# A change to a kernel

A Trainium2 kernel in raw Bass. Each change is traced through the code before it is run; then its result is given, and at the end why.

## The inputs

From the reference program:

~~~python
kernel_name = 'mk_vit_tower_d4_tok_img768_r4_236d19'
~~~

The reference program's inputs, by name, type and shape:

~~~text
x: float32 [16, 3, 96, 96]
L0_tok_W: float32 [768, 192]
L0_tok_b: float32 [192]
L0_attn_w_qkv: float32 [576, 192]
L0_attn_b_qkv: float32 [576]
L0_attn_w_proj: float32 [192, 192]
L0_attn_b_proj: float32 [192]
L0_ffn_w_gate: float32 [192, 16]
L0_ffn_expert_bias: float32 [16]
L0_ffn_wg: float32 [16, 192, 384]
L0_ffn_wu: float32 [16, 192, 384]
L0_ffn_wd: float32 [16, 384, 192]
L0_ffn_swg: float32 [192, 384]
L0_ffn_swu: float32 [192, 384]
L0_ffn_swd: float32 [384, 192]
L1_attn_Wq: float32 [192, 192]
L1_attn_bq: float32 [192]
L1_attn_Wk: float32 [192, 192]
L1_attn_bk: float32 [192]
L1_attn_Wv: float32 [192, 192]
L1_attn_bv: float32 [192]
L1_ffn_wq: float32 [192, 192]
L1_ffn_bq: float32 [192]
L1_ffn_wk: float32 [192, 192]
L1_ffn_bk: float32 [192]
L1_ffn_wv: float32 [192, 192]
L1_ffn_bv: float32 [192]
L1_ffn_wo: float32 [192, 192]
L1_ffn_bo: float32 [192]
L1_ffn_ln1_g: float32 [192]
L1_ffn_ln1_b: float32 [192]
L1_ffn_ln2_g: float32 [192]
L1_ffn_ln2_b: float32 [192]
L1_ffn_fc1_w: float32 [768, 192]
L1_ffn_fc1_b: float32 [768]
L1_ffn_fc2_w: float32 [192, 768]
L1_ffn_fc2_b: float32 [192]
L1_ffn_r_ln_g: float32 [192]
L1_ffn_r_ln_b: float32 [192]
L1_ffn_r_in_w: float32 [128, 192]
L1_ffn_r_in_b: float32 [128]
L1_ffn_r_o1_w: float32 [128, 256]
L1_ffn_r_o1_b: float32 [128]
L1_ffn_r_o2_w: float32 [64, 128]
L1_ffn_r_o2_b: float32 [64]
L1_ffn_r_o3_w: float32 [4, 64]
L1_ffn_r_o3_b: float32 [4]
L1_ffn_lra_down: float32 [3, 64, 192]
L1_ffn_lra_up: float32 [3, 192, 64]
L2_attn_A: float32 [192, 16]
L2_attn_W_delta: float32 [192, 192]
L2_attn_delta_bias: float32 [192]
L2_attn_W_B: float32 [3072, 192]
L2_attn_W_C: float32 [3072, 192]
L2_ffn_Wg: float32 [128, 192]
L2_ffn_e_bias: float32 [128]
L2_ffn_W_gate_up: float32 [128, 192, 928]
L2_ffn_W_down: float32 [128, 464, 192]
L2_ffn_Wsg: float32 [192, 928]
L2_ffn_Wsu: float32 [192, 928]
L2_ffn_Wsd: float32 [928, 192]
L3_attn_W_qkv: float32 [192, 576]
L3_attn_b_qkv: float32 [576]
L3_attn_W_proj: float32 [192, 192]
L3_attn_b_proj: float32 [192]
L3_ffn_gate_w: float32 [192, 16]
L3_ffn_gate_b: float32 [16]
L3_ffn_fc1_w: float32 [16, 192, 384]
L3_ffn_fc1_b: float32 [16, 384]
L3_ffn_ln_w: float32 [16, 384]
L3_ffn_ln_b: float32 [16, 384]
L3_ffn_fc2_w: float32 [16, 384, 192]
L3_ffn_fc2_b: float32 [16, 192]
~~~

## The kernel

This version passes the check below. Parts that the changes do not touch are left out, as marked.

~~~python
from contextlib import ExitStack
import numpy as np
import concourse.bass as bass
from concourse import mybir
F32 = mybir.dt.float32
F32R = mybir.dt.float32r
U32 = mybir.dt.uint32
ALU = mybir.AluOpType
ACT = mybir.ActivationFunctionType
AX = mybir.AxisListType
IMAGES, SEQ, DIM = 16, 36, 192
TOKENS = IMAGES * SEQ
Q = 96
HALF = TOKENS // 2
# ... lines 15 to 21 left out
STATES = 16
SCAN_TILES = 24
# ... lines 24 to 64 left out
        self.nc, self.dram, self.of_layer = nc, dram, []
        self.h = ctx.enter_context(nc.sbuf_tensor("h", [Q, 2, TOKENS], F32))
        self.x_full = ctx.enter_context(nc.sbuf_tensor("xn", [128, 2, TOKENS], F32))
        self.xn = self.x_full[0:Q, :, :]
        self.psum = ctx.enter_context(nc.psum_tensor("bank", [128, 8 * 512], F32))
        self.bank = [self.psum[:, 512 * i:512 * i + 512] for i in range(8)]
        self.loaded = {g: ctx.enter_context(nc.semaphore(f"loaded_{g}")) for g in GROUPS}
        self.zero = ctx.enter_context(nc.sbuf_tensor("zero", [128, ZEROS * DIM], F32))
# ... lines 73 to 85 left out
    def pair(self, i):
        return cols(self.psum[:, 1024 * i:1024 * i + 1024], 2)
    def sem(self, name):
        s = self.nc.alloc_semaphore(name)
        self.of_layer.append(s)
        return s
    def load_table(self, func):
        at = self.table_loads
# ... lines 94 to 99 left out
def cols(ap, n):
    return ap.rearrange("p (n m) -> p n m", n=n)
def spread(ap, axis, n):
    a = ap.unsqueeze(axis)
    shape = list(a.shape)
    shape[axis] = n
    return a.broadcast_to(shape)
def chained(eng, sem):
    count = [0]
    def link(ins):
        count[0] += 1
        ins.then_inc(sem, 1)
        eng.wait_ge(sem, count[0])
    return link
def load_all(T):
    nc = T.nc
    with ExitStack() as ctx:
# ... lines 117 to 120 left out
        block = ctx.enter_context(nc.Block())
        W = cols(T.p["tokW"], PATCH_K)
        @block.sync
        def _(sp):
            sp.dma_start(T.packed["tok"][:, :], T.dram["tok"]).then_inc(T.loaded["tok"], 16)
            sp.dma_start(wtok[:, 0:3, :], T.dram["patches"][:, 0:3, :]).then_inc(patches_in, 16)
            sp.dma_start(wtok[:, 3:6, :], T.dram["patches"][:, 3:6, :]).then_inc(patches_in, 16)
            for g in GROUPS:
                if g != "tok":
                    sp.dma_start(T.packed[g][:, :], T.dram[g]).then_inc(T.loaded[g], 16)
            sp.wait_ge(zero_ready, 1)
            for k, m in MOE.items():
                for r in range(0, m["rows"] // 128, ZEROS):
                    n = min(ZEROS, m["rows"] // 128 - r)
                    sp.dma_start(T.rows[k][128 * r:128 * (r + n), :].rearrange("(p a) d -> p (a d)", p=128),
                                 T.zero[:, 0:n * DIM]).then_inc(T.zeroed, 16)
            sp.wait_ge(T.loaded["const"], 16)
        @block.vector
        def _(dve):
            dve.memset(T.zero[:, :], 0.0).then_inc(zero_ready, 1)
            dve.memset(T.x_full[Q:128, :, :], 0.0)
        @block.tensor
        def _(pe):
            pe.wait_ge(T.loaded["tok"], 16)
            pe.wait_ge(patches_in, 32)
            for u in range(4):
                m, s = u // 2, HALF * (u % 2)
                for k in range(PATCH_K):
                    mm = pe.matmul(T.bank[u][0:Q, 0:HALF], W[:, k, Q * m:Q * m + Q], wtok[:, k, s:s + HALF],
                                   start=(k == 0), stop=(k == PATCH_K - 1))
                mm.then_inc(products, 1)
        @block.scalar
        def _(act):
            for u in range(4):
                m, s = u // 2, HALF * (u % 2)
                act.wait_ge(products, u + 1)
                act.activation(T.h[:, m, s:s + HALF], T.bank[u][0:Q, 0:HALF], ACT.Identity,
                               bias=T.p["tokb"][:, m:m + 1])
def wake(T, bank, n):
    for _ in range(n):
        T.nc.tensor.matmul(bank[:, :], T.p["ones"], T.packed["const"][:, 0:512], start=True, stop=True)
def layer_norm(T, name, x, out, meanwhile=None, on_pool=None, affine=(), func=None):
# ... lines 163 to 179 left out
        block = ctx.enter_context(nc.Block())
        if meanwhile:
            @block.sync
            def _(sp):
                meanwhile(sp)
        if on_pool:
            @block.gpsimd
            def _(pool):
                on_pool(pool)
# ... lines 189 to 249 left out
def linear(T, name, outs, terms, lhsT, rhs, by_act=None, by_dve=None, size=Q, after=None, on_pool=None):
# ... lines 251 to 258 left out
        block = ctx.enter_context(nc.Block())
        @block.tensor
        def _(pe):
            for u, (m, at) in enumerate(units):
                if u >= 8:
                    if on_act[u - 8]:
                        pe.wait_ge(act_took, sum(on_act[:u - 7]))
                    else:
                        pe.wait_ge(dve_took, u - 7 - sum(on_act[:u - 7]))
                for k in range(terms):
                    mm = pe.matmul(T.bank[u % 8][0:sizes[m], 0:HALF], lhsT(m, k), rhs(k, at),
                                   start=(k == 0), stop=(k == terms - 1))
                mm.then_inc(products, 1)
        @block.scalar
        def _(act):
            for u, (m, at) in enumerate(units):
                if on_act[u]:
                    act.wait_ge(products, u + 1)
                    by_act(m, at, T.bank[u % 8][0:sizes[m], 0:HALF]).then_inc(act_took, 1)
        @block.vector
        def _(dve):
            for u, (m, at) in enumerate(units):
                if not on_act[u]:
                    dve.wait_ge(products, u + 1)
                    by_dve(m, at, T.bank[u % 8][0:sizes[m], 0:HALF]).then_inc(dve_took, 1)
        if after or on_pool:
            @block.gpsimd
            def _(pool):
                if on_pool:
                    on_pool(pool)
                if after:
                    for u, (m, at) in enumerate(units):
                        pool.wait_ge(dve_took, u + 1)
                        after(m, at)
def values_by_token(T, name, x, w, v, group, bias=None, clear=None):
    nc = T.nc
    units = TOKENS // group // 2
    with ExitStack() as ctx:
        products = T.sem(f"{name}_products")
        taken = T.sem(f"{name}_taken")
        cleared = T.sem(f"{name}_cleared")
        block = ctx.enter_context(nc.Block())
        if clear is not None:
            @block.gpsimd
            def _(pool):
                pool.memset(clear, 0.0).then_inc(cleared, 1)
        @block.tensor
        def _(pe):
            for u in range(units):
                if u >= 8:
                    pe.wait_ge(taken, u - 7)
                for j in range(2):
                    at = group * (2 * u + j)
                    for c in range(2):
                        mm = pe.matmul(T.bank[u % 8][0:group, DIM * j:DIM * j + DIM], x[:, c, at:at + group], w[:, c, :],
                                       start=(c == 0), stop=(c == 1))
                mm.then_inc(products, 1)
        @block.vector
        def _(dve):
            if clear is not None:
                dve.wait_ge(cleared, 1)
            for u in range(units):
                dve.wait_ge(products, u + 1)
                got = cols(T.bank[u % 8][0:group, 0:2 * DIM], 2)
                if bias is None:
                    dve.tensor_copy(v[:, 2 * u:2 * u + 2, :], got).then_inc(taken, 1)
                else:
                    dve.tensor_tensor(v[:, 2 * u:2 * u + 2, :], got, spread(bias, 1, 2), ALU.add).then_inc(taken, 1)
def wide_attention(T, name, qk, v, softmax_scale, linear_scale, take):
    nc = T.nc
    per = PAIRS // 2
    with ExitStack() as ctx:
# ... lines 331 to 334 left out
        sem = lambda what: T.sem(f"{name}_{what}")
        scored, lowered, exps, probs, turned, turned_in, summed = map(
            sem, ("scored", "lowered", "exps", "probs", "turned", "turned_in", "summed"))
        step = sem("dve_step")
        block = ctx.enter_context(nc.Block())
# ... lines 340 to 392 left out
        def _(act):
            if softmax_scale:
                for g in range(2):
                    part = sm[:, per * g:per * g + per, :]
                    act.wait_ge(lowered, g + 1)
                    act.activation(part, part, ACT.Exp, scale=softmax_scale).then_inc(exps, 1)
                for g in range(2):
                    act.wait_ge(turned, g + 1)
                    act.copy(probs_t[:, per * g:per * g + per, :], cols(T.bank[2 + g][0:PAIR, 0:PAIR * per], per))\
                        .then_inc(turned_in, 1)
def head_attention(T, name, qk, v, vb, att, sparse):
# ... lines 404 to 409 left out
    with ExitStack() as ctx:
        def sb(what, shape, dt=F32):
            return ctx.enter_context(nc.sbuf_tensor(f"{name}_{what}", shape, dt))
        sem = lambda what: T.sem(f"{name}_{what}")
# ... lines 414 to 422 left out
        spread_q, scored, sc_in, lowered, exps, probs, turned, cleared, pt_in, pv, pv_out, mixed, step = map(
            sem, ("spread_q", "scored", "sc_in", "lowered", "exps", "probs", "turned", "cleared", "pt_in", "pv",
                  "pv_out", "mixed", "dve_step"))
        block = ctx.enter_context(nc.Block())
        @block.gpsimd
        def _(pool):
            pool.memset(pt[:, :, :], 0.0).then_inc(cleared, 1)
# ... lines 430 to 565 left out
def biased(T, out, bias, func=ACT.Identity):
    def take(m, at, psum):
        return T.nc.scalar.activation(out[:, m, at], psum, func, bias=bias[:, m:m + 1])
    return take
def layer0_attention(T):
    nc, p = T.nc, T.p
    with ExitStack() as ctx:
# ... lines 573 to 576 left out
        linear(T, "a0_qk_proj", 4, 2, lambda m, k: w[:, k, Q * m:Q * m + Q], lambda k, at: T.x_full[:, k, at],
               by_act=biased(T, qk, p["l0qkvb"]))
# ... lines 579 to 582 left out
        w2 = cols(p["l0proj"], 2)
# ... lines 584 to 596 left out
def layer1_block(T):
    nc, p = T.nc, T.p
    with ExitStack() as outer:
# ... lines 600 to 606 left out
        with ExitStack() as ctx:
            def sb(what, shape):
                return ctx.enter_context(nc.sbuf_tensor(f"b1_{what}", shape, F32))
# ... lines 610 to 619 left out
            linear(T, "b1_rin", 1, 2, lambda m, k: win[:, k, :], lambda k, at: yr[:, k, at],
                   by_act=biased(T, e, p["rinb"], ACT.Gelu), size=128)
            summed = T.sem("b1_summed")
            with nc.Block() as block:
                @block.vector
                def _(dve):
                    ev = e[:, 0, :].rearrange("p (b t) -> p b t", b=IMAGES)
                    dve.tensor_reduce(g[:, :], ev[:, :, 1:SEQ], AX.X, ALU.add).then_inc(summed, 1)
                    dve.wait_ge(summed, 1)
                    dve.tensor_scalar(gb[:, 0, :].rearrange("p (b t) -> p b t", b=IMAGES), spread(g[:, :], 2, SEQ),
                                      1.0 / (SEQ - 1), None, ALU.mult)
            wo1 = cols(p["ro1"], 2)
            linear(T, "b1_ro1", 1, 2, lambda m, k: wo1[:, k, :], lambda k, at: (e if k == 0 else gb)[:, 0, at],
                   by_act=biased(T, h1, p["ro1b"], ACT.Gelu), size=128)
            linear(T, "b1_ro2", 1, 1, lambda m, k: p["ro2"], lambda k, at: h1[:, 0, at],
                   by_act=biased(T, h2, p["ro2b"], ACT.Gelu), size=64)
# ... lines 636 to 640 left out
                def _(dve):
                    for b in range(2):
                        dve.tensor_tensor(bits[:, b, :], lg[:, 2 * b + 1, :], lg[:, 2 * b, :], ALU.is_gt)\
                            .then_inc(chosen, 1)
                    dve.wait_ge(chosen, 2)
                    for b in range(2):
                        dve.memset(bits[:, b, :].rearrange("p (b t) -> p b t", b=IMAGES)[:, :, 0:1], 1.0)
        with ExitStack() as ctx:
            def sb(what, shape):
                return ctx.enter_context(nc.sbuf_tensor(f"b1_{what}", shape, F32))
# ... lines 651 to 659 left out
            linear(T, "b1_wo", 2, 2, lambda m, k: wo[:, k, Q * m:Q * m + Q], lambda k, at: att[:, k, at],
                   by_dve=lambda m, at, psum: nc.vector.scalar_tensor_tensor(
                       res[:, m, at], psum, p["mob"][:, m:m + 1], bits[0:Q, 0, at], ALU.add, ALU.mult),
                   after=add_unit(T, res, x))
        with ExitStack() as ctx:
            def sb(what, shape):
                return ctx.enter_context(nc.sbuf_tensor(f"b1_{what}", shape, F32))
# ... lines 667 to 679 left out
            w1, w2 = cols(T.full["fc1"], 2), cols(p["fc2"], 6)
            linear(T, "b1_fc1", 6, 2, lambda m, k: w1[:, k, 128 * m:128 * m + 128], lambda k, at: xf[:, k, at],
                   by_act=biased(T, mid, p["fc1b"], ACT.Gelu), size=128)
            linear(T, "b1_fc2", 2, 6, lambda m, k: w2[:, k, Q * m:Q * m + Q], lambda k, at: mid[:, k, at],
                   by_dve=lambda m, at, psum: nc.vector.scalar_tensor_tensor(
                       ff[:, m, at], psum, p["fc2b"][:, m:m + 1], bits[0:Q, 1, at], ALU.add, ALU.mult),
                   after=add_unit(T, res, ff))
        with ExitStack() as ctx:
            def sb(what, shape):
                return ctx.enter_context(nc.sbuf_tensor(f"b1_{what}", shape, F32))
            d01 = sb("d01", [128, TOKENS])
            d2 = sb("d2", [64, TOKENS])
            def take_down(m, at, psum):
                out, chosen = ((d01, sel[:, 0, :]), (d2, sel[0:64, 1, :]))[m]
                return nc.vector.tensor_tensor(out[:, at], psum, chosen[:, at], ALU.mult)
            down = cols(p["ldown"], 2)
            linear(T, "b1_down", 2, 2, lambda m, k: down[:, k, 128 * m:min(128 * m + 128, DIM)], lambda k, at: res[:, k, at],
                   by_dve=take_down, size=[128, 64],
                   on_pool=lambda pool: pool.tensor_tensor(T.h[:, :, :], T.h[:, :, :], res[:, :, :], ALU.add))
            linear(T, "b1_up", 2, 2, lambda m, k: (p["lup01"] if k == 0 else p["lup2"])[:, Q * m:Q * m + Q],
                   lambda k, at: (d01 if k == 0 else d2)[:, at],
                   by_dve=lambda m, at, psum: nc.vector.tensor_tensor(T.h[:, m, at], T.h[:, m, at], psum, ALU.add))
def add_unit(T, out, x):
    def add(m, at):
        return T.nc.gpsimd.tensor_tensor(out[:, m, at], out[:, m, at], x[:, m, at], ALU.add)
# ... lines 705 to 784 stand in the diff
                rest = of(t)
                first, last = (t == 2, t == n_tiles - 1) if rest else (t == 0, t == n_tiles - 2)
# ... lines 787 to 797 stand in the diff
                if t + 1 < n_tiles:
                    pe.wait_ge(low, t + 2)
                    pe.wait_ge(b_out, t + 1)
                    project(t + 1, 0, b_made)
# ... lines 802 to 807 stand in the diff
            pe.wait_ge(y_out, 2)
            for s in range(2):
                at = slice(HALF * s, HALF * s + HALF)
                pe.matmul(T.bank[s][0:Q, 0:HALF], p["ident"][:, 0:Q], y_wide[:, at], start=True, stop=True)
                pe.matmul(T.bank[2 + s][0:Q, 0:HALF], p["wide2h"], y_wide[:, at], start=True, stop=False)
                mm = pe.matmul(T.bank[2 + s][0:Q, 0:HALF], p["rest2h"], y_rest[:, at], start=False, stop=True)
                mm.then_inc(y_laid, 1)
# ... lines 815 to 873 stand in the diff
            for s in range(2):
                dve.wait_ge(y_laid, s + 1)
                for c in range(2):
                    at = slice(HALF * s, HALF * s + HALF)
                    dve.tensor_tensor(T.h[:, c, at], T.h[:, c, at], T.bank[2 * c + s][0:Q, 0:HALF], ALU.add)
def experts(T, key):
    nc, m = T.nc, MOE[key]
    K, B, N = m["top"], m["blocks"], m["width"] // m["chunks"]
    C = m["chunks"] * m["shared"]
    with ExitStack() as ctx:
        def sb(what, shape, dt=F32):
            return ctx.enter_context(nc.sbuf_tensor(f"{key}_{what}", shape, dt))
# ... lines 886 to 890 left out
        xt = sb("xt", [TILE, TILES, DIM])
        scattered = [T.sem(f"{key}_scattered{i}") for i in range(2)]
        with ExitStack() as inner:
            first, second = T.dram[f"{key}s1"], T.dram[f"{key}s2"]
            s1 = inner.enter_context(nc.sbuf_tensor(f"{key}_s1", [128, first.shape[1]], F32))
            s2 = inner.enter_context(nc.sbuf_tensor(f"{key}_s2", list(second.shape), F32))
            def meanwhile(sp):
                sp.dma_start(s1[0:Q, :], first).then_inc(shared_in, 16)
                sp.dma_start(s2[:, :], second).then_inc(shared_in, 16)
                sp.wait_ge(T.loaded[f"{key}a"], 16)
                sp.wait_ge(T.zeroed, 16 * sum(-(-x["rows"] // (128 * ZEROS)) for x in MOE.values()))
                sp.wait_ge(shared_in, 32)
# ... lines 903 to 907 left out
def route(T, key, weight, slot, fetch, plan, s1, s2, xt, scattered):
    nc, p, m = T.nc, T.p, MOE[key]
    E, K, B, R, CAP = m["experts"], m["top"], m["blocks"], m["block"], m["cap"]
    N = m["width"] // m["chunks"]
    C = m["chunks"] * m["shared"]
# ... lines 913 to 919 left out
    with ExitStack() as ctx:
        def sb(what, shape, dt=F32):
            return ctx.enter_context(nc.sbuf_tensor(f"{key}_{what}", shape, dt))
        sem = lambda what: T.sem(f"{key}_{what}")
# ... lines 924 to 928 left out
        before = sb("before_tile", [TILE, TILES + 1, E])
# ... lines 930 to 934 left out
        count, over, nblk, first, last = sb("count", [128, 1]), sb("over", [128, TILES]), sb("nblk", [128, 1]), sb("first", [128, 1]), sb("last", [128, 1])
        member, member2 = sb("member", [128, B]), sb("member2", [128, B])
        start_row = sb("start_row", [TILE, E])
        hid = sb("s_hid", [N, C, TOKENS])
        upv = sb("s_up", [N, C, TOKENS]) if not normed else sb("s_xc", [N, C, TOKENS])
        if normed:
            stat_s, eps = sb("s_stat", [N, 2, HALF]), sb("s_eps", [128, 1])
            mean_made, mean_in, centred, squared, var_made, dev_in, inverted, scaled, eps_set = map(
                sem, ("s_mean_made", "s_mean_in", "s_centred", "s_squared", "s_var_made", "s_dev_in", "s_inverted",
                      "s_scaled", "s_eps_set"))
        (x_turned, xt_in, logits_made, scored, soft, masked, located, counted, blocks_known, starts_made, members,
         planned, step, s_made, s_out, s_hidden, s_down, slots_known) = map(
            sem, ("x_turned", "xt_in", "logits_made", "scored", "soft", "masked", "located", "counted", "blocks_known",
                  "starts_made", "members", "planned", "dve_step", "s_made", "s_out", "s_hidden", "s_down",
                  "slots_known"))
# ... lines 950 to 956 stand in the diff
            for g in range(2):
                for j in range(HT):
                    i = HT * g + j
                    for c in range(2):
                        mm = pe.matmul(T.bank[g][0:TILE, E * j:E * j + E], T.xn[:, c, TILE * i:TILE * i + TILE],
                                       w[:, c, :], start=(c == 0), stop=(c == 1))
                mm.then_inc(logits_made, 1)
            for i in range(TILES):
                for c in range(2):
                    mm = pe.transpose(T.bank[5 + i // 2][0:TILE, DIM * (i % 2) + Q * c:DIM * (i % 2) + Q * c + Q],
                                      T.xn[:, c, TILE * i:TILE * i + TILE], p["ident"][0:Q, 0:Q])
# ... lines 968 to 1034 left out
        def _(act):
# ... lines 1036 to 1056 left out
            if normed:
# ... lines 1058 to 1068 left out
                for s in range(2):
                    at = slice(HALF * s, HALF * s + HALF)
                    act.wait_ge(scaled, s + 1)
                    for f in range(C):
                        gain = C * DIM + C + f
                        ins = act.activation(upv[:, f, at], hid[:, f, at], ACT.Identity, scale=s2[:, gain:gain + 1],
                                             bias=s2[:, gain + C:gain + C + 1])
# ... lines 1076 to 1100 left out
        def _(dve):
# ... lines 1102 to 1194 left out
            if normed:
                for s in range(2):
                    dve.wait_ge(dev_in, s + 1)
                    dve.reciprocal(stat_s[:, s, :], stat_s[:, s, :]).then_inc(inverted, 1)
# ... lines 1199 to 1207 left out
def scatter(pool, rows, xt, slot, k, scattered):
    for i in range(TILES):
        pool.indirect_dma_start(rows[:, :], bass.IndirectOffsetOnAxis(ap=slot[:, k, i:i + 1], axis=0),
                                xt[:, i, :], None).then_inc(scattered, 16)
def run_blocks(T, key, rows, plan, xt_rows, slot, scattered):
    nc, p, m = T.nc, T.p, MOE[key]
    B, R, I, C, K, group = m["blocks"], m["block"], m["width"], m["chunks"], m["top"], m["group"]
    N = I // C
    normed = key == "L3"
    w1_d, w2_d = T.dram[f"{key}w1"], T.dram[f"{key}w2"]
    W1, W2 = w1_d.shape[2], w2_d.shape[2]
    EXPERTS = w1_d.shape[0]
    product = [T.bank[2 * j] for j in range(STEP)]
    other = [T.bank[2 * j + 1] for j in range(STEP)]
    with ExitStack() as ctx:
        def sb(what, shape, n=STEP):
# ... lines 1224 to 1230 stand in the diff
            eps = ctx.enter_context(nc.sbuf_tensor(f"{key}_eps", [128, 1], F32))
        loaded = [sem(f"loaded{j}") for j in range(BUFS)]
        stored = [sem(f"stored{j}") for j in range(STEP)]
        turned, xt_in, gate, up, acted, hidden, down, y_in = map(
            sem, ("turned", "xtb_in", "gate", "up", "acted", "hidden", "down", "y_in"))
        means, centred, squared, variances, deviated, inverted, scaled, pool_seen, eps_set = map(
# ... lines 1237 to 1239 left out
        block = ctx.enter_context(nc.Block())
# ... lines 1241 to 1252 left out
        def _(sp):
            sp.sem_inc(down, BUFS)
            def step(r, q, s):
                for j in range(STEP):
                    b = q * STEP + j
                    e = sp.value_load(plan[0:1, bass.ds(b, 1)], min_val=0, max_val=EXPERTS - 1)
                    sp.wait_ge(down, b + 1)
                    sp.dma_start(w1[s + j][0:Q, :], w1_d[bass.ds(e, 1), :, :].rearrange("e p n -> (e p) n"))\
                        .then_inc(loaded[s + j], 16)
                    sp.dma_start(w2[s + j][:, :], w2_d[bass.ds(e, 1), :, :].rearrange("e p n -> (e p) n"))\
                        .then_inc(loaded[s + j], 16)
                    if normed:
                        sp.dma_start(yb2[s + j][:, :], T.dram["L3b2"][bass.ds(e, 1), :]).then_inc(loaded[s + j], 16)
                sp.wait_ge(scattered[0], 16 * (K - 1) * TILES)
                sp.wait_ge(scattered[1], 16 * TILES)
                for j in range(STEP):
                    sp.dma_start(xr[s + j][:, :], rows[bass.ds((q * STEP + j) * R, R), :]).then_inc(loaded[s + j], 16)
            steps_in_use(sp, step)
        @block.tensor
        def _(pe):
# ... lines 1273 to 1275 left out
            pe.wait_ge(padded, STEP + BUFS)
            def step(r, q, s):
                for j in range(STEP):
                    pe.wait_ge(loaded[s + j], r * loads + loads)
# ... lines 1280 to 1294 left out
                if normed:
                    for j in range(STEP):
                        pe.wait_ge(acted, q * STEP + j + 1)
                        for f in range(C):
                            mm = pe.matmul(other[j][0:N, 0:R], p["mean384"], hid[j][:, f, :],
                                           start=(f == 0), stop=(f == C - 1))
                        mm.then_inc(means, 1)
                    for j in range(STEP):
                        pe.wait_ge(squared, q * STEP + j + 1)
                        for f in range(C):
                            mm = pe.matmul(other[j][0:N, R:2 * R], p["mean384"], sq[j][:, f, :],
                                           start=(f == 0), stop=(f == C - 1))
                        mm.then_inc(variances, 1)
# ... lines 1308 to 1314 stand in the diff
                        mm = pe.matmul(product[j][0:R, 0:DIM], act_out[j][:, f, :], w[:, f, :],
                                       start=(f == 0 and not normed), stop=(f == C - 1))
                    mm.then_inc(down, 1)
            steps_in_use(pe, step)
        @block.scalar
        def _(act):
# ... lines 1321 to 1324 left out
            def step(r, q, s):
                for j in range(STEP):
                    act.wait_ge(gate, q * STEP + j + 1)
                    got = cols(product[j][0:N, 0:C * R], C)
                    if not normed:
                        act.activation(hid[j][:, :, :], got, ACT.Silu).then_inc(acted, 1)
                    else:
                        for f in range(C):
                            ins = act.activation(hid[j][:, f, :], got[:, f, :], ACT.Gelu,
                                                 bias=w2[s + j][:, C * DIM + f:C * DIM + f + 1])
                        ins.then_inc(acted, 1)
                if normed:
                    T.load_table(ACT.Sqrt)
                    for j in range(STEP):
                        act.wait_ge(centred, q * STEP + j + 1)
                        act.activation(sq[j][:, :, :], act_out[j][:, :, :], ACT.Square).then_inc(squared, 1)
# ... lines 1341 to 1345 left out
                for j in range(STEP):
                    act.wait_ge(down, q * STEP + j + BUFS + 1)
                    act.wait_ge(stored[j], q * 16 + 16)
                    act.copy(y[j][:, :], product[j][0:R, 0:DIM]).then_inc(y_in, 1)
                    act.wait_ge(y_in, q * STEP + j + STEP + 1)
                    act.dma_start(rows[bass.ds((q * STEP + j) * R, R), :], y[j][:, :]).then_inc(stored[j], 16)
# ... lines 1352 to 1356 left out
        def _(dve):
            if normed:
                dve.memset(eps[:, :], EPS).then_inc(eps_set, 1)
            for j in range(STEP):
                dve.memset(xt[j][Q:128, :, :], 0.0).then_inc(padded, 1)
            for j in range(BUFS):
                dve.memset(w1[j][Q:128, :], 0.0).then_inc(padded, 1)
            def step(r, q, s):
                for j in range(STEP):
                    dve.wait_ge(turned, q * STEP + j + 1)
                    dve.tensor_copy(xt[j][0:Q, :, :], cols(other[j][0:Q, 0:2 * R], 2)).then_inc(xt_in, 1)
# ... lines 1368 to 1386 left out
        def _(pool):
            for k in range(m["early"], K):
                scatter(pool, rows, xt_rows, slot, k, scattered[k == K - 1])
            if normed:
                def step(r, q, s):
                    for j in range(STEP):
                        pool.wait_ge(scaled, q * STEP + j + 1)
                        pool.sem_inc(pool_seen, 1)
                        for f in range(C):
                            gain = C * DIM + C + f
                            ins = pool.tensor_scalar(act_out[j][:, f, :], hid[j][:, f, :], w2[s + j][:, gain:gain + 1],
                                                     w2[s + j][:, gain + C:gain + C + 1], ALU.mult, ALU.add)
                        ins.then_inc(hidden, 1)
                steps_in_use(pool, step)
# ... lines 1401 to 1404 left out
        def sb(what, shape):
            return ctx.enter_context(nc.sbuf_tensor(f"{key}_{what}", shape, F32))
        sem = lambda what: T.sem(f"{key}_{what}")
# ... lines 1408 to 1412 left out
        block = ctx.enter_context(nc.Block())
        @block.gpsimd
        def _(pool):
            for i in range(TILES):
                for k in range(K):
                    pool.indirect_dma_start(got[:, k, i, :], None, rows[0:m["rows"], :],
                                            bass.IndirectOffsetOnAxis(ap=fetch[:, k, i:i + 1], axis=0))\
                        .then_inc(fetched[i], 16)
# ... lines 1421 to 1441 left out
        def _(pe):
            for half in range(2):
                if half:
                    wake(T, T.bank[7], WARM)
                for c in range(2):
                    for j in range(HT):
                        pe.wait_ge(added, K * (HT * half + j + 1))
                        mm = pe.transpose(T.bank[2 * half + c][0:Q, TILE * j:TILE * j + TILE],
                                          acc[:, HT * half + j, Q * c:Q * c + Q], p["ident"][0:TILE, 0:TILE])
                    mm.then_inc(turned, 1)
def layer3_attention(T):
    nc, p = T.nc, T.p
    with ExitStack() as ctx:
        def sb(what, shape):
            return ctx.enter_context(nc.sbuf_tensor(f"a3_{what}", shape, F32))
        qk, v, att = sb("qk", [Q, 4, TOKENS]), sb("v", [128, IMAGES, DIM]), sb("att", [Q, 2, TOKENS])
        w = cols(T.full["aqkv"], 2)
        linear(T, "a3_qk", 4, 2, lambda m, k: w[:, k, Q * m:Q * m + Q], lambda k, at: T.x_full[:, k, at],
               by_act=biased(T, qk, p["aqkvb"]))
# ... lines 1461 to 1463 left out
        w2 = cols(p["aproj"], 2)
# ... lines 1465 to 1473 left out
        block = ctx.enter_context(nc.Block())
        @block.tensor
        def _(pe):
            for i in range(TILES):
                for c in range(2):
                    mm = pe.transpose(T.bank[i // 2][0:TILE, DIM * (i % 2) + Q * c:DIM * (i % 2) + Q * c + Q],
                                      T.h[:, c, TILE * i:TILE * i + TILE], p["ident"][0:Q, 0:Q])
                if i % 2:
                    mm.then_inc(turned, 1)
        @block.vector
        def _(dve):
            for u in range(TILES // 2):
                dve.wait_ge(turned, u + 1)
                dve.tensor_copy(out[:, 2 * u:2 * u + 2, :], cols(T.bank[u][0:TILE, 0:2 * DIM], 2)).then_inc(taken, 1)
        @block.sync
        def _(sp):
            sp.wait_ge(taken, TILES // 2)
            sp.dma_start(T.dram["out"].rearrange("(i p) d -> p i d", p=TILE), out[:, :, :]).then_inc(stored, 16)
            sp.wait_ge(stored, 16)
STAGES = ["tok", "L0a", "L0f", "L1a", "L1f", "L2a", "L2f", "L3a", "L3f"]
def build(nc, dram, stages=STAGES):
    with ExitStack() as ctx:
        T = Tower(nc, ctx, dram)
# ... lines 1497 to 1516 left out
def constants():
    i = np.arange(128)
    pair = np.arange(PAIR) // SEQ
# ... lines 1520 to 1531 left out
def scan_channels():
    d, n = np.zeros((SCAN_TILES, 128), int), np.zeros((SCAN_TILES, 128), int)
    lane = np.arange(128)
    for t in range(SCAN_TILES):
        pair, r = t // 3, t % 3
# ... lines 1537 to 1539 left out
def layout(x):
# ... lines 1541 to 1543 left out
    f.update(tokW=chunks(x["L0_tok_W"], 128), tokb=vec(x["L0_tok_b"]),
             l0qkv=fm(x["L0_attn_w_qkv"].T), l0qkvb=vec(x["L0_attn_b_qkv"]), l0proj=fm(x["L0_attn_w_proj"].T),
             l0projb=vec(x["L0_attn_b_proj"]), L0gate=fm(x["L0_ffn_w_gate"]), L0gateb=rows(x["L0_ffn_expert_bias"], TILE),
             l1q=fm(x["L1_attn_Wq"].T), l1k=fm(x["L1_attn_Wk"].T), l1v=fm(x["L1_attn_Wv"].T),
             l1qkb=vec(x["L1_attn_bq"], x["L1_attn_bk"]), l1vb=rows(x["L1_attn_bv"], PAIR))
    b = {k[7:]: v for k, v in x.items() if k.startswith("L1_ffn_")}
    f.update(mq=fm(b["wq"].T), mk=fm(b["wk"].T), mv=fm(b["wv"].T), mo=fm(b["wo"].T), mqkvb=vec(b["bq"], b["bk"], b["bv"]),
             mob=vec(b["bo"]), ln1=vec(b["ln1_g"], b["ln1_b"]), ln2=vec(b["ln2_g"], b["ln2_b"]),
             rln=vec(b["r_ln_g"], b["r_ln_b"]), fc1=fm(b["fc1_w"].T), fc1b=b["fc1_b"].reshape(6, 128).T,
             fc2=chunks(b["fc2_w"].T, 128), fc2b=vec(b["fc2_b"]), rin=fm(b["r_in_w"].T), rinb=b["r_in_b"][:, None],
             ro1=chunks(b["r_o1_w"].T, 128), ro1b=b["r_o1_b"][:, None], ro2=b["r_o2_w"].T, ro2b=b["r_o2_b"][:, None],
             ro3=b["r_o3_w"].T, ro3b=rows(b["r_o3_b"], 128), ldown=fm(b["lra_down"].reshape(192, DIM).T),
             lup01=b["lra_up"][:2].transpose(0, 2, 1).reshape(128, DIM), lup2=b["lra_up"][2].T)
    A = x["L2_attn_A"]
    wide_and_rest = np.concatenate([np.arange(DIM), np.arange(128, DIM)])
    at_d, at_n = scan_channels()
    i, j, k = np.arange(Q)[:, None], np.arange(128), np.arange(128)[:, None]
    f.update(sD=fm(x["L2_attn_W_delta"].T[:, wide_and_rest]), sDb=x["L2_attn_delta_bias"][wide_and_rest].reshape(2, 128).T,
             sA=A[at_d, at_n].T,
             xsel=np.concatenate([i == j, i + Q == j, i + Q == 128 + j % 64], axis=1),
             restsum=k % 64 == np.arange(64), wide2h=k - Q == np.arange(Q), rest2h=k[:64] + 128 - Q == np.arange(Q),
# ... lines 1565 to 1568 left out
    for g, items in GROUPS.items():
        t = out[g] = np.zeros((128, WIDTHS[g]), np.float32)
        at = 0
        for name, parts, n in items:
            t[0:parts, at:at + n] = f[name]
# ... lines 1574 to 1585 stand in the diff
    out["L0s2"] = second(x["L0_ffn_swd"][None], 128)[0]
    out["L2w1"] = first(x["L2_ffn_W_gate_up"])
    out["L2w2"] = second(x["L2_ffn_W_down"], 116)
    out["L2s1"] = first(np.concatenate([x["L2_ffn_Wsg"], x["L2_ffn_Wsu"]], axis=1)[None])[0]
    out["L2s2"] = second(x["L2_ffn_Wsd"][None], 116)[0]
    out["L3w1"] = first(x["L3_ffn_fc1_w"])
    cols3 = [x[k].reshape(16, 3, 128).transpose(0, 2, 1) for k in ("L3_ffn_fc1_b", "L3_ffn_ln_w", "L3_ffn_ln_b")]
    out["L3w2"] = np.concatenate([second(x["L3_ffn_fc2_w"], 128)] + cols3, axis=2)
    out["L3s1"], out["L3s2"] = out["L3w1"][0], out["L3w2"][0]
    out["L3b2"] = x["L3_ffn_fc2_b"]
    return {k: np.ascontiguousarray(v) for k, v in out.items()}
def kernel(**inputs):
# ... lines 1598 to 1601 left out
    dram = {k: nc.dram_tensor(f"in_{k}", a.shape, F32, kind="ExternalInput").ap() for k, a in arrays.items()}
    dram["out"] = nc.dram_tensor("out_h", (TOKENS, DIM), F32, kind="ExternalOutput").ap()
# ... lines 1604 to 1606 left out
~~~

## The check

Each version is built for the chip and then run in the instruction-level simulator with its race detector on. The run must end, and the outputs must be finite and agree with the reference within bounds. A version can fail by a data race, a semaphore race, a deadlock, NaN or inf, wrong values, a read of memory that it has not written, or a refusal by the build. The simulator fills memory that was never written with NaN and refuses most reads of bytes that still belong to an earlier tile.

## Change 1, to the kernel above

~~~diff
--- before.py
+++ after.py
@@ -705,80 +705,58 @@
     return add
 def selective_scan(T):
     nc, p = T.nc, T.p
-    n_tiles = SCAN_TILES
+    n_tiles, NB, NW = SCAN_TILES, 3, 4
+    WIDE_AT, REST_AT = 2, 3
     with ExitStack() as ctx:
         def sb(what, shape, dt=F32):
             return ctx.enter_context(nc.sbuf_tensor(f"ssm_{what}", shape, dt))
         sem = lambda what: T.sem(f"ssm_{what}")
-        pre, mag, delta, xs = (sb(x, [128, 2, TOKENS]) for x in ("pre", "mag", "delta", "xs"))
+        relu, mag, delta, xs = (sb(x, [128, 2, TOKENS]) for x in ("relu", "mag", "delta", "xs"))
         inv_a = sb("inv_a", [128, n_tiles])
-        wbc = [sb(f"wbc{i}", [128, 4 * 128]) for i in range(3)]
-        w_high = [sb(f"w_high{i}", [128, 4 * 128], F32R) for i in range(2)]
-        w_low = [sb(f"w_low{i}", [128, 4 * 128], F32R) for i in range(2)]
-        x_high, x_low = (sb(x, [128, 2, TOKENS], F32R) for x in ("x_high", "x_low"))
-        decay, bsel, bx, drive, state, out = ([sb(f"{x}{i}", [128, TOKENS]) for i in range(2)]
+        wbc = [sb(f"wbc{i}", [128, 512]) for i in range(NW)]
+        w_high = [sb(f"w_high{i}", [128, 512], F32R) for i in range(NW)]
+        w_low = [sb(f"w_low{i}", [128, 512], F32R) for i in range(NW)]
+        x_high, x_low, x_mixed, x_top = (sb(x, [128, TOKENS], F32R) for x in ("x_high", "x_low", "x_mixed", "x_top"))
+        decay, bsel, bx, drive, state, out = ([sb(f"{x}{i}", [128, TOKENS]) for i in range(NB)]
                                               for x in ("decay", "bsel", "bx", "drive", "state", "out"))
         y_wide, y_rest = sb("y_wide", [128, TOKENS]), sb("y_rest", [64, TOKENS])
-        loaded = [sem(f"loaded{i}") for i in range(3)]
+        loaded = [sem(f"loaded{i}") for i in range(NW)]
+        (laid, pre_made, abs_made, relu_made, soft, delta_made, xs_in, x_split, high, low, b_made, c_made, decayed, b_out,
+         bx_made, driven, reset, scanned, read_out, summed, y_out, y_laid) = map(
+            sem, ("laid", "pre_made", "abs_made", "relu_made", "soft", "delta_made", "xs_in", "x_split", "high", "low",
+                  "b_made", "c_made", "decayed", "b_out", "bx_made", "driven", "reset", "scanned", "read_out", "summed",
+                  "y_out", "y_laid"))
         wd = cols(T.full["sD"], 2)
-        linear(T, "ssm_delta", 2, 2, lambda m, k: wd[:, k, 128 * m:128 * m + 128], lambda k, at: T.x_full[:, k, at],
-               by_act=biased(T, pre, p["sDb"]), size=128)
-        soft, high_x, cleared, laid = sem("soft"), sem("high_x"), sem("cleared"), sem("laid")
-        def load(sp, t):
-            sp.dma_start(wbc[t % 3][0:Q, :], T.dram["wBC"][t, :, :]).then_inc(loaded[t % 3], 16)
-        with nc.Block() as block:
-            @block.tensor
-            def _(pe):
-                for j in range(2):
-                    for s in range(2):
-                        for c in range(j, 2):
-                            mm = pe.matmul(T.bank[4 + 2 * j + s][:, 0:HALF], p["xsel"][:, 128 * (c + j):128 * (c + j) + 128],
-                                           T.xn[:, c, HALF * s:HALF * s + HALF], start=(c == j), stop=(c == 1))
-                    mm.then_inc(laid, 1)
-            @block.scalar
-            def _(act):
-                link = chained(act, soft)
-                link(act.activation(mag[:, :, :], pre[:, :, :], ACT.Abs))
-                link(act.activation(mag[:, :, :], mag[:, :, :], ACT.Exp, scale=-1.0))
-                link(act.activation(mag[:, :, :], mag[:, :, :], ACT.Ln, bias=1.0))
-            @block.vector
-            def _(dve):
-                for j in range(3):
-                    dve.memset(wbc[j][Q:128, :], 0.0).then_inc(cleared, 1)
-                dve.reciprocal(inv_a[:, :], p["sA"])
-                dve.tensor_copy(x_high[:, :, :], T.x_full[:, :, :]).then_inc(high_x, 1)
-                dve.wait_ge(high_x, 1)
-                dve.tensor_tensor(x_low[:, :, :], T.x_full[:, :, :], x_high[:, :, :], ALU.subtract)
-                for j in range(2):
-                    dve.wait_ge(laid, j + 1)
-                    dve.tensor_copy(cols(xs[:, j, :], 2), T.pair(2 + j)[:, :, 0:HALF])
-                dve.wait_ge(soft, 3)
-                dve.scalar_tensor_tensor(delta[:, :, :], pre[:, :, :], 0.0, mag[:, :, :], ALU.max, ALU.add)
-            @block.sync
-            def _(sp):
-                for t in range(3):
-                    load(sp, t)
-        high, low, b_made, c_made, decayed, b_out, bx_made, driven, reset, scanned, read_out, summed, y_out, y_laid = map(
-            sem, ("high", "low", "b_made", "c_made", "decayed", "b_out", "bx_made", "driven", "reset", "scanned", "read_out",
-                  "summed", "y_out", "y_laid"))
         block = ctx.enter_context(nc.Block())
-        B_AT, C_AT, WIDE_AT, REST_AT = 0, 1, 2, 3
         def of(t):
             return int(t % 3 == 2)
         @block.sync
         def _(sp):
-            for t in range(3, n_tiles):
-                sp.wait_ge(low, t - 2)
-                load(sp, t)
+            for t in range(n_tiles):
+                if t >= NW:
+                    sp.wait_ge(low, t - NW + 1)
+                sp.dma_start(wbc[t % NW][:, :], T.dram["wBC"][t, :, :]).then_inc(loaded[t % NW], 16)
         @block.tensor
         def _(pe):
-            def project(t, a, made):
+            for j in range(2):
+                for s in range(2):
+                    for c in range(j, 2):
+                        mm = pe.matmul(T.bank[2 * j + s][:, 0:HALF], p["xsel"][:, 128 * (c + j):128 * (c + j) + 128],
+                                       T.xn[:, c, HALF * s:HALF * s + HALF], start=(c == j), stop=(c == 1))
+                mm.then_inc(laid, 1)
+            for m in range(2):
                 for s in range(2):
                     for k in range(2):
-                        w_at = 128 * (2 * a + k)
-                        for n, (w, x) in enumerate(((w_high, x_high), (w_high, x_low), (w_low, x_high))):
-                            mm = pe.matmul(T.bank[2 * (C_AT if a else B_AT) + s][:, 0:HALF], w[t % 2][:, w_at:w_at + 128],
-                                           x[:, k, HALF * s:HALF * s + HALF], start=(k == 0 and n == 0), stop=(k == 1 and n == 2))
+                        mm = pe.matmul(T.bank[4 + 2 * m + s][:, 0:HALF], wd[:, k, 128 * m:128 * m + 128],
+                                       T.x_full[:, k, HALF * s:HALF * s + HALF], start=(k == 0), stop=(k == 1))
+                mm.then_inc(pre_made, 1)
+            def project(t, a, made):
+                terms = ((w_high, 0, x_high), (w_high, 0, x_low), (w_low, 0, x_high), (w_high, 1, x_mixed), (w_low, 1, x_top))
+                for s in range(2):
+                    for n, (w, k, x) in enumerate(terms):
+                        at = 256 * k + 128 * a
+                        mm = pe.matmul(T.bank[2 * a + s][:, 0:HALF], w[t % NW][:, at:at + 128],
+                                       x[:, HALF * s:HALF * s + HALF], start=(n == 0), stop=(n == len(terms) - 1))
                 mm.then_inc(made, 1)
             def sum_states(t):
                 pe.wait_ge(read_out, t + 1)
@@ -787,11 +765,13 @@
                 for s in range(2):
                     if rest:
                         mm = pe.matmul(T.bank[2 * REST_AT + s][0:64, 0:HALF], p["restsum"],
-                                       out[t % 2][:, HALF * s:HALF * s + HALF], start=first, stop=last)
+                                       out[t % NB][:, HALF * s:HALF * s + HALF], start=first, stop=last)
                     else:
                         mm = pe.matmul(T.bank[2 * WIDE_AT + s][:, 0:HALF], p["ident"],
-                                       out[t % 2][:, HALF * s:HALF * s + HALF], start=first, stop=last)
+                                       out[t % NB][:, HALF * s:HALF * s + HALF], start=first, stop=last)
                 mm.then_inc(summed, 1)
+            pe.wait_ge(xs_in, 2)
+            pe.wait_ge(x_split, 5)
             pe.wait_ge(low, 1)
             project(0, 0, b_made)
             for t in range(n_tiles):
@@ -802,6 +782,8 @@
                 if t:
                     pe.wait_ge(read_out, t)
                 project(t, 1, c_made)
+                if t == 1:
+                    pe.wait_ge(relu_made, 2)
                 if t:
                     sum_states(t - 1)
             sum_states(n_tiles - 1)
@@ -815,59 +797,93 @@
         @block.scalar
         def _(act):
             def split_high(t):
-                act.wait_ge(loaded[t % 3], 16 * (t // 3) + 16)
-                if t >= 2:
-                    act.wait_ge(c_made, t - 1)
-                act.copy(w_high[t % 2][:, :], wbc[t % 3][:, :]).then_inc(high, 1)
-            act.wait_ge(cleared, 3)
+                act.wait_ge(loaded[t % NW], 16 * (t // NW) + 16)
+                if t >= NW:
+                    act.wait_ge(c_made, t - NW + 1)
+                act.copy(w_high[t % NW][:, :], wbc[t % NW][:, :]).then_inc(high, 1)
             split_high(0)
             split_high(1)
+            for m in range(2):
+                act.wait_ge(pre_made, m + 1)
+                act.activation(cols(mag[:, m, :], 2), T.pair(2 + m)[:, :, 0:HALF], ACT.Abs, bias=p["sDb"][:, m:m + 1])\
+                    .then_inc(abs_made, 1)
+            act.wait_ge(abs_made, 2)
+            act.activation(mag[:, :, :], mag[:, :, :], ACT.Exp, scale=-1.0).then_inc(soft, 1)
+            act.wait_ge(soft, 1)
+            act.activation(mag[:, :, :], mag[:, :, :], ACT.Ln, bias=1.0).then_inc(soft, 1)
+            split_high(2)
             for t in range(n_tiles):
-                if t >= 2:
-                    act.wait_ge(scanned, t - 1)
-                act.activation(decay[t % 2][:, :], delta[:, of(t), :], ACT.Exp, scale=p["sA"][:, t:t + 1]).then_inc(decayed, 1)
-                if t >= 2:
-                    act.wait_ge(bx_made, t - 1)
+                if t >= NB:
+                    act.wait_ge(bx_made, t - NB + 1)
                 act.wait_ge(b_made, t + 1)
-                act.activation(cols(bsel[t % 2][:, :], 2), T.pair(B_AT)[:, :, 0:HALF], ACT.Copy, scale=inv_a[:, t:t + 1])\
+                act.activation(cols(bsel[t % NB][:, :], 2), T.pair(0)[:, :, 0:HALF], ACT.Copy, scale=inv_a[:, t:t + 1])\
                     .then_inc(b_out, 1)
-                if t + 2 < n_tiles:
-                    split_high(t + 2)
+                if t == 0:
+                    act.wait_ge(delta_made, 1)
+                if t >= NB:
+                    act.wait_ge(scanned, t - NB + 1)
+                act.activation(decay[t % NB][:, :], delta[:, of(t), :], ACT.Exp, scale=p["sA"][:, t:t + 1]).then_inc(decayed, 1)
+                if t + 3 < n_tiles:
+                    split_high(t + 3)
             act.wait_ge(summed, n_tiles)
             act.copy(cols(y_rest[:, :], 2), T.pair(REST_AT)[0:64, :, 0:HALF]).then_inc(y_out, 1)
         @block.gpsimd
         def _(pool):
             def split_low(t):
                 pool.wait_ge(high, t + 1)
-                pool.tensor_tensor(w_low[t % 2][:, :], wbc[t % 3][:, :], w_high[t % 2][:, :], ALU.subtract).then_inc(low, 1)
+                if t >= NW:
+                    pool.wait_ge(c_made, t - NW + 1)
+                pool.tensor_tensor(w_low[t % NW][:, :], wbc[t % NW][:, :], w_high[t % NW][:, :], ALU.subtract).then_inc(low, 1)
             split_low(0)
             split_low(1)
+            split_low(2)
             for t in range(n_tiles):
-                if t >= 2:
-                    pool.wait_ge(driven, t - 1)
+                if t >= NB:
+                    pool.wait_ge(driven, t - NB + 1)
                 pool.wait_ge(b_out, t + 1)
-                pool.tensor_tensor(bx[t % 2][:, :], bsel[t % 2][:, :], xs[:, of(t), :], ALU.mult).then_inc(bx_made, 1)
-                if t + 2 < n_tiles:
-                    split_low(t + 2)
+                if t == 0:
+                    pool.wait_ge(xs_in, 2)
+                pool.tensor_tensor(bx[t % NB][:, :], bsel[t % NB][:, :], xs[:, of(t), :], ALU.mult).then_inc(bx_made, 1)
+                if t + 3 < n_tiles:
+                    split_low(t + 3)
         @block.vector
         def _(dve):
+            dve.tensor_copy(x_top[64:128, :], T.zero[64:128, 0:TOKENS]).then_inc(x_split, 1)
+            dve.reciprocal(inv_a[:, :], p["sA"])
+            for j in range(2):
+                dve.wait_ge(laid, j + 1)
+                dve.tensor_copy(cols(xs[:, j, :], 2), T.pair(j)[:, :, 0:HALF]).then_inc(xs_in, 1)
+            dve.wait_ge(xs_in, 2)
+            dve.tensor_copy(x_high[:, :], xs[:, 0, :]).then_inc(x_split, 1)
+            dve.tensor_copy(x_mixed[:, :], xs[:, 1, :]).then_inc(x_split, 1)
+            dve.wait_ge(x_split, 3)
+            dve.tensor_tensor(x_low[:, :], xs[:, 0, :], x_high[:, :], ALU.subtract).then_inc(x_split, 1)
+            dve.tensor_copy(x_top[0:64, :], x_mixed[0:64, :])
+            dve.tensor_tensor(x_mixed[64:128, :], xs[64:128, 1, :], x_mixed[64:128, :], ALU.subtract).then_inc(x_split, 1)
+            for m in range(2):
+                dve.wait_ge(abs_made, m + 1)
+                dve.tensor_scalar(cols(relu[:, m, :], 2), T.pair(2 + m)[:, :, 0:HALF], p["sDb"][:, m:m + 1], 0.0, ALU.add, ALU.max)\
+                    .then_inc(relu_made, 1)
+            dve.wait_ge(relu_made, 2)
+            dve.wait_ge(soft, 2)
+            dve.tensor_tensor(delta[:, :, :], relu[:, :, :], mag[:, :, :], ALU.add).then_inc(delta_made, 1)
             for t in range(n_tiles):
-                d, st = decay[t % 2], state[t % 2]
+                d, st = decay[t % NB], state[t % NB]
                 dve.wait_ge(decayed, t + 1)
                 dve.wait_ge(bx_made, t + 1)
-                dve.scalar_tensor_tensor(drive[t % 2][:, :], d[:, :], 1.0, bx[t % 2][:, :], ALU.subtract, ALU.mult)\
+                dve.scalar_tensor_tensor(drive[t % NB][:, :], d[:, :], 1.0, bx[t % NB][:, :], ALU.subtract, ALU.mult)\
                     .then_inc(driven, 1)
                 dve.wait_ge(driven, t + 1)
                 dve.memset(d[:, :].rearrange("p (b t) -> p b t", t=SEQ)[:, :, 0:1], 0.0).then_inc(reset, 1)
                 dve.wait_ge(reset, t + 1)
-                if t >= 2:
-                    dve.wait_ge(read_out, t - 1)
-                dve.tensor_tensor_scan(st[:, :], d[:, :], drive[t % 2][:, :], 0.0, ALU.mult, ALU.add).then_inc(scanned, 1)
+                if t >= NB:
+                    dve.wait_ge(read_out, t - NB + 1)
+                dve.tensor_tensor_scan(st[:, :], d[:, :], drive[t % NB][:, :], 0.0, ALU.mult, ALU.add).then_inc(scanned, 1)
                 dve.wait_ge(scanned, t + 1)
                 dve.wait_ge(c_made, t + 1)
-                if t >= 2:
-                    dve.wait_ge(summed, t - 1)
-                dve.tensor_tensor(cols(out[t % 2][:, :], 2), cols(st[:, :], 2), T.pair(C_AT)[:, :, 0:HALF], ALU.mult)\
+                if t >= NB:
+                    dve.wait_ge(summed, t - NB + 1)
+                dve.tensor_tensor(cols(out[t % NB][:, :], 2), cols(st[:, :], 2), T.pair(1)[:, :, 0:HALF], ALU.mult)\
                     .then_inc(read_out, 1)
             dve.wait_ge(summed, n_tiles)
             dve.tensor_copy(cols(y_wide[:, :], 2), T.pair(WIDE_AT)[:, :, 0:HALF]).then_inc(y_out, 1)
@@ -950,7 +966,7 @@
         block = ctx.enter_context(nc.Block())
         w = cols(p[f"{key}gate"], 2)
         w1 = cols(s1[:, :], 2)
-        w2 = cols(s2[:, 0:C * DIM], C)
+        w2 = cols(s2[0:N, 0:C * DIM], C)
         WIDE = C * N
         @block.tensor
         def _(pe):
@@ -1224,7 +1240,7 @@
             return [ctx.enter_context(nc.sbuf_tensor(f"{key}_{what}{j}", shape, F32)) for j in range(n)]
         sem = lambda what: T.sem(f"{key}_{what}")
         BUFS = SETS * STEP
-        w1, w2, xr, xt, hid, act_out, y = (sb("w1", [128, W1], BUFS), sb("w2", [N, W2], BUFS), sb("xr", [R, DIM], BUFS),
+        w1, w2, xr, xt, hid, act_out, y = (sb("w1", [128, W1], BUFS), sb("w2", [128, W2], BUFS), sb("xr", [R, DIM], BUFS),
                                            sb("xtb", [128, 2, R]), sb("hid", [N, C, R]), sb("act", [N, C, R]), sb("yb", [R, DIM]))
         if normed:
             sq, sd, yb2 = sb("sq", [N, C, R]), sb("sd", [N, R]), sb("b2", [1, DIM], BUFS)
@@ -1308,7 +1324,7 @@
                     wake(T, product[STEP - 1], BRIDGE)
                 for j in range(STEP):
                     pe.wait_ge(hidden, q * STEP + j + 1)
-                    w = cols(w2[s + j][:, 0:C * DIM], C)
+                    w = cols(w2[s + j][0:N, 0:C * DIM], C)
                     if normed:
                         pe.matmul(product[j][0:R, 0:DIM], p["ones"][0:1, 0:R], yb2[s + j][:, :], start=True, stop=False)
                     for f in range(C):
@@ -1574,12 +1590,14 @@
             at += n
     im = x["x"].reshape(IMAGES, 3, 6, 16, 6, 16).transpose(1, 3, 5, 0, 2, 4).reshape(PATCH_K, 128, TOKENS)
     out["patches"] = np.ascontiguousarray(im.transpose(1, 0, 2))
-    bc = np.stack([x["L2_attn_W_B"], x["L2_attn_W_C"]]).reshape(2, DIM, STATES, 2, Q)[:, at_d, at_n]
-    out["wBC"] = bc.transpose(1, 4, 0, 3, 2).reshape(SCAN_TILES, Q, 4 * 128)
+    bc = np.stack([x["L2_attn_W_B"], x["L2_attn_W_C"]]).reshape(2, DIM, STATES, DIM)[:, at_d, at_n]
+    rows_of = np.concatenate([np.arange(128), 128 + np.arange(128) % 64])
+    out["wBC"] = bc[:, :, :, rows_of].reshape(2, SCAN_TILES, 128, 2, 128).transpose(1, 4, 3, 0, 2).reshape(SCAN_TILES, 128, 512)
     def first(w):
         return w.reshape(w.shape[0], 2, Q, w.shape[2]).transpose(0, 2, 1, 3).reshape(w.shape[0], Q, -1)
     def second(w, n):
-        return w.reshape(w.shape[0], -1, n, DIM).transpose(0, 2, 1, 3).reshape(w.shape[0], n, -1)
+        w = w.reshape(w.shape[0], -1, n, DIM).transpose(0, 2, 1, 3).reshape(w.shape[0], n, -1)
+        return np.concatenate([w, np.zeros((w.shape[0], 128 - n, w.shape[2]), w.dtype)], axis=1)
     out["L0w1"] = first(np.concatenate([x["L0_ffn_wg"], x["L0_ffn_wu"]], axis=2))
     out["L0w2"] = second(x["L0_ffn_wd"], 128)
     out["L0s1"] = first(np.concatenate([x["L0_ffn_swg"], x["L0_ffn_swu"]], axis=1)[None])[0]
~~~

### Trace

1. The diff, hunk by hunk.
 - Scan setup: `pre` becomes `relu`. `wbc`, `w_high` and `w_low` get `NW` = 4 slots of 512 floats, and six work buffers get `NB` = 3. `x_high` and `x_low` shrink to [128, TOKENS], joined by `x_mixed` and `x_top`. There are 22 named semaphores, and the `linear` call and first block are folded into one block.
 - SP: one load loop of 128-row tiles.
 - PE: `laid` in banks 0-3, `pre` in banks 4-7, a five-term `project`, and new waits `xs_in`, `x_split`, `relu_made`.
 - ACT: Abs from PSUM, Exp, Ln; `split_high` runs three ahead; `bsel` precedes `decay`.
 - Pool and DVE: three-slot rotation, input splits, relu, delta.
 - Experts: `w2` is padded to 128 rows, and reads take `[0:N]`.
 - Layout: `wBC` is rebuilt and `second` pads.

2. Does `wBC` match `at = 256 * k + 128 * a`? After indexing, `bc` is (2, 24, 128 lanes, 192). `rows_of` makes the last axis 256, split into (2, 128). `transpose(1, 4, 3, 0, 2)` gives (tile, row, k, a, lane), so the column is 256k + 128a + lane. The match is exact, and a tile is [128, 512], as `wbc` is.

3. Do the five terms sum the full product? `xsel` puts dims 0..127 in `xs[:, 0]` and dim 128 + j%64 in `xs[:, 1]`. `rows_of` has the same order. `x_mixed` holds the high part in rows 0-63 and, after the in-place subtract, the low part in rows 64-127. With `w_high` chunk 1 duplicated, that term gives w_high·(high + low). `x_top` holds high in rows 0-63 and zeros below, so `w_low` counts once. The only product missing is low·low, which the old three-term form also omitted.

4. Is every byte of the splits written before PE reads? DVE increments `x_split` at: `x_top[64:128]` (1), `x_high` (2), `x_mixed` (3), `x_low` (4), subtract (5). `dve.wait_ge(x_split, 3)` orders the reads of `x_high` and `x_mixed`. The copy `x_top[0:64, :]` has no increment, but it stands before the subtract that raises 5. The Trainium skill's TensorE page gives VectorE as strict FIFO, and the subtract's completion signal follows that copy in the queue. The subtract touches rows 64-127 only, so the copy's source, rows 0-63, is not overwritten. PE has `pe.wait_ge(x_split, 5)`, which closes this. Both SBUF inputs of the subtract start at partition 64, one quadrant.

5. `T.zero[64:128, 0:TOKENS]` needs `ZEROS * DIM` ≥ 576, that is ZEROS ≥ 3. The constant's line is left out, so this bound is not settled here. The contents were written by the memset in `load_all`, and later visible uses only read them.

6. PSUM at the start. `laid` fills banks 0,1 then 2,3; DVE reads `T.pair(j)` after `laid` j+1. `pre` fills 4,5 then 6,7; ACT reads `T.pair(2 + m)` after `pre_made` m+1. Can DVE's relu meet ACT in one bank? `dve.wait_ge(abs_made, m + 1)` makes ACT finish pair 2+m first; ACT may then be in the other pair. `project(0, 0)` overwrites banks 0,1 only after `xs_in` 2. `sum_states(0)` overwrites banks 4,5 after `relu_made` 2, which implies both Abs reads ended.

7. PSUM in the loop. `project(t+1, 0)` into banks 0,1 follows `b_out` t+1, ACT's last read there. `project(t, 1)` into banks 2,3 follows `read_out` t. Sums stay in 4-7, read only after `summed` 24. The final matmuls into 0-3 follow `y_out` 2, behind both engines' last reads.

8. Softplus. Abs halves raise `abs_made` to 2, Exp waits 2, Ln waits `soft` 1, and delta waits `relu_made` 2 and `soft` 2. `decay` at t=0 waits `delta_made` 1. `inv_a` is written on DVE before `x_split` 5, and ACT's `bsel` follows `b_made` 1, which follows that wait.

9. Weight slots. t=4 uses slot 0: SP waits `low` 1, so Pool has read `wbc[0]`, and Pool had waited `high` 1. `split_high(4)` waits `loaded[0]` 32 and `c_made` 1. `split_low(4)` waits `high` 5 and `c_made` 1. For t=23 (slot 3), SP waits `low` 20, `loaded[3]` must reach 96, and `c_made` 20 covers tile 19. Each load is issued after the previous one on its semaphore was consumed.

10. Work slots. At t=3, `bsel` waits `bx_made` 1, `decay` waits `scanned` 1, `bx` waits `driven` 1, state waits `read_out` 1 and `out` waits `summed` 1: tile 0 each time. At t=23 each is 21, meaning tile 20, the same slot 2. `drive[t % NB]` was consumed by an earlier scan that DVE itself waited for.

11. Deadlock? The start runs `laid`, `pre` on PE, then ACT's splits and Abs; `xs` on DVE needs only `laid`. At t=0 PE needs `low` 2 and `b_out` 1, and ACT issues `bsel` before waiting for `delta_made`. DVE's delta needs only Abs and Ln, already ahead on ACT. At t=1 ACT's `split_high(4)` wants `c_made` 1, which PE reaches in trip 0 after `b_out` 1.
 For a middle trip t=10, ACT wants `c_made` 10 from PE trip 9. That needs `low` 11 (Pool trip 7), `b_out` 10 (given) and `read_out` 9 (DVE tile 8). None needs ACT's trip 10. DVE's tile 10 wants `summed` 8, from `sum_states(7)` in PE trip 8. On the last trip PE skips the next projection, and `split_high` stops at tile 23.

12. Expert padding. `second` for L2 yields 116 + 12 zero rows, so both `s2` and `w2` DMAs are 128 to 128. The matmuls read `[0:N]`, N = 116 beside [N, ...] activations. For 128-row cases the concatenation adds zero rows of height 0, and the L3 concatenation still has 128 rows.

13. Space. Five extra 2048-byte tiles and six 2304-byte tiles add 24064 bytes per partition; `x_*` stays at 9216. The packed groups and tower total are left out, so the sum cannot be formed. The scan's own buffers come to about 98 KB of the roughly 208 KiB.

14. No ordering or arithmetic fault follows from the printed lines. The riskiest new access is PE's read of `x_top`, whose upper half lacks its own increment; `pe.wait_ge(x_split, 5)` closes it. The residual doubts are the hidden ZEROS and the unseen SBUF total. The expectation is that the version passes.

Verdict before the run: it passes the check (chance of passing: 86 in 100).

### Result

The version passed the check. It also gave the right result on a Trainium2 chip.

## Why change 1 passed

A near version failed with a data race:

~~~text
PsumBankConflict: PSUM bank conflict (core 0): Activation READ(bank) and the earlier DVE READ(bank) both use PSUM bank 4, partitions 0-31, and nothing orders them: the earlier instruction is DVE instruction #301 and engine Activation is only synchronized with DVE instructions through #291.
[cut]
~~~

From that version to this one:

~~~diff
--- before.py
+++ after.py
@@ -784,5 +784,4 @@
                 project(t, 1, c_made)
                 if t == 1:
-                    pe.wait_ge(abs_made, 2)
                     pe.wait_ge(relu_made, 2)
                 if t:
@@ -863,5 +862,5 @@
             dve.tensor_tensor(x_mixed[64:128, :], xs[64:128, 1, :], x_mixed[64:128, :], ALU.subtract).then_inc(x_split, 1)
             for m in range(2):
-                dve.wait_ge(pre_made, m + 1)
+                dve.wait_ge(abs_made, m + 1)
                 dve.tensor_scalar(cols(relu[:, m, :], 2), T.pair(2 + m)[:, :, 0:HALF], p["sDb"][:, m:m + 1], 0.0, ALU.add, ALU.max)\
                     .then_inc(relu_made, 1)
~~~

The softplus start is where it could most easily have broken: ACT's Abs and DVE's relu both read `T.pair(2 + m)`, banks 4 and 5 for m = 0, then 6 and 7. `dve.wait_ge(abs_made, m + 1)` holds DVE back until ACT's read of the same pair has completed. While DVE's relu reads banks 4 and 5, ACT can only be in other banks (6 and 7 for the second Abs, or 0 and 1 for the first `bsel`) or in SBUF work. The same wait makes `relu_made` 2 imply that both Abs reads ended, so PE's `pe.wait_ge(relu_made, 2)` protects banks 4 and 5 before `sum_states(0)` writes them.

The near version had `dve.wait_ge(pre_made, m + 1)` there, the same condition that ACT waits on, so both readers were released together. Its message reports an Activation read and DVE instruction #301, a read, on bank 4, partitions 0-31, with nothing ordering them. The pair is likely Abs and relu for m = 0: the message names engines, not lines, but Abs for m = 0 is the scan's only printed ACT read of bank 4.

The deciding rule is in the Trainium skill's PSUM page: two engines may not access one bank and 32-partition quadrant at once, reads against reads included. The message agrees. The near version on a chip: not run.

The trace in hindsight. Step 6 decided it: it asked whether relu can meet ACT in one bank and closed that with `dve.wait_ge(abs_made, m + 1)`, the line the near version lacked. Recounted and right: 22 semaphores, `c_made` 20 and `loaded[3]` 96 at tile 23, 21 for the work slots there, and 24064 added bytes.

Steps 5 and 13 rested on left-out lines, the value of ZEROS and the SBUF total. The pass settles both: the build found space, and the read of `T.zero[64:128, 0:TOKENS]` was accepted. Step 14 named `x_top` as the riskiest access; the near run shows the bank 4 reads were a real one, already closed in step 6.

To carry over. When a change makes two engines read one PSUM bank directly, check that the second reader waits on the first reader's completion, not just on the matmul that both need, since two reads of one bank and quadrant already collide.
